# A change to a kernel

A Trainium2 kernel in raw Bass. Each change is traced through the code before it is run; then its result is given, and at the end why.

## The inputs

From the reference program:

~~~python
kernel_name = 'mk_metaformer_d4_conv_nchw384_r4_38385e'
~~~

The reference program's inputs, by name, type and shape:

~~~text
x: float32 [16, 96, 16, 16]
L0_conv_w_large: float32 [96, 1, 13, 13]
L0_conv_w_small: float32 [96, 1, 3, 3]
L0_conv_g_l: float32 [96]
L0_conv_b_l: float32 [96]
L0_conv_m_l: float32 [96]
L0_conv_v_l: float32 [96]
L0_conv_g_s: float32 [96]
L0_conv_b_s: float32 [96]
L0_conv_m_s: float32 [96]
L0_conv_v_s: float32 [96]
L0_conv_g_i: float32 [96]
L0_conv_b_i: float32 [96]
L0_conv_m_i: float32 [96]
L0_conv_v_i: float32 [96]
L0_ffn_gate_w: float32 [96, 4]
L0_ffn_gate_b: float32 [4]
L0_ffn_w1: float32 [4, 96, 384]
L0_ffn_b1: float32 [4, 384]
L0_ffn_w2: float32 [4, 384, 96]
L0_ffn_b2: float32 [4, 96]
L1_conv_Wq: float32 [96, 24]
L1_conv_q_scale: float32 [96]
L1_conv_q_bias: float32 [96]
L1_conv_Wk: float32 [96, 96]
L1_conv_k_scale: float32 [96]
L1_conv_k_bias: float32 [96]
L1_conv_Wv: float32 [192, 96]
L1_conv_v_scale: float32 [192]
L1_conv_v_bias: float32 [192]
L1_conv_Wp: float32 [24, 192]
L1_conv_p_scale: float32 [24]
L1_conv_p_bias: float32 [24]
L1_conv_Wo: float32 [96, 24]
L1_conv_o_scale: float32 [96]
L1_conv_o_bias: float32 [96]
L1_ffn_gate_w: float32 [96, 4]
L1_ffn_gate_b: float32 [4]
L1_ffn_w1: float32 [4, 96, 384]
L1_ffn_b1: float32 [4, 384]
L1_ffn_w2: float32 [4, 384, 96]
L1_ffn_b2: float32 [4, 96]
L2_conv_w_v: float32 [96, 1, 3, 3]
L2_conv_b_v: float32 [96]
L2_conv_w_q: float32 [96, 1, 3, 3]
L2_conv_b_q: float32 [96]
L2_conv_w_k: float32 [96, 1, 3, 3]
L2_conv_b_k: float32 [96]
L2_conv_w_off1: float32 [96, 1, 3, 3]
L2_conv_b_off1: float32 [96]
L2_conv_ln_g: float32 [96]
L2_conv_ln_b: float32 [96]
L2_conv_w_off2: float32 [2, 96]
L2_conv_w_out: float32 [96, 96]
L2_ffn_gate_w: float32 [96, 4]
L2_ffn_gate_b: float32 [4]
L2_ffn_w1: float32 [4, 96, 384]
L2_ffn_b1: float32 [4, 384]
L2_ffn_w2: float32 [4, 384, 96]
L2_ffn_b2: float32 [4, 96]
L3_conv_wq_dw: float32 [96, 1, 3, 3]
L3_conv_wq_bn_g: float32 [96]
L3_conv_wq_bn_b: float32 [96]
L3_conv_wq_bn_m: float32 [96]
L3_conv_wq_bn_v: float32 [96]
L3_conv_wq_pw: float32 [128, 96]
L3_conv_wkv_dw: float32 [96, 1, 3, 3]
L3_conv_wkv_bn_g: float32 [96]
L3_conv_wkv_bn_b: float32 [96]
L3_conv_wkv_bn_m: float32 [96]
L3_conv_wkv_bn_v: float32 [96]
L3_conv_wkv_pw: float32 [256, 96]
L3_conv_wo: float32 [96, 128]
L3_conv_bo: float32 [96]
L3_ffn_W1: float32 [384, 96]
L3_ffn_b1: float32 [384]
L3_ffn_W2: float32 [96, 384]
L3_ffn_b2: float32 [96]
~~~

## The kernel

This version passes the check below. Parts that the changes do not touch are left out, as marked.

~~~python
from contextlib import ExitStack
import numpy as np
import concourse.bass as bass
from concourse import mybir
F32 = mybir.dt.float32
F32R = mybir.dt.float32r
ALU = mybir.AluOpType
ACT = mybir.ActivationFunctionType
AX = mybir.AxisListType
P = 128
C = 96
CB = C + 1
NI = 16
SIDE = 16
PIX = SIDE * SIDE
NT = NI * PIX // P
HALF = C // 2
KL, KS = 13, 3
GC = P // SIDE
NG = C // GC
NE, HID = 4, 4 * C
# ... lines 22 to 24 left out
HEADS, KD, DH = 6, 16, 32
DS = C // 4
SG = HEADS // 2
# ... lines 28 to 31 left out
BN_EPS = 1e-5
def wait(eng, sem, count):
    if isinstance(count, int) and count <= 0:
        return
    eng.wait_ge(sem, count)
class Chain:
    def __init__(self, eng, sem, start=0):
        self.eng, self.sem, self.start, self.n = eng, sem, start, 0
    def sync(self, ins):
        ins.then_inc(self.sem, 1)
        self.n += 1
        self.eng.wait_ge(self.sem, self.start + self.n)
def stay_awake(pe, bank, ident, count):
    for _ in range(count):
        pe.matmul(bank[:, 0:P], ident[:, :], ident[:, :], start=True, stop=True)
def layernorm_stats(dve, chain, tiles, stats, mean, var, eps, rows=P):
    n = len(tiles)
    for j, tile in enumerate(tiles):
        last = dve.bn_stats(stats[0:rows, j, :], tile)
# ... lines 51 to 58 left out
def layernorm_apply(dve, chain, tiles, outs, stats, mean, rstd, rows=P):
# ... lines 60 to 64 left out
        last = dve.tensor_scalar(out, tile, mean[0:rows, j:j + 1], rstd[0:rows, j:j + 1],
                                 ALU.subtract, ALU.mult)
    return last
class Scope:
    def __init__(self, nc, ctx, tag):
        self.nc, self.ctx, self.tag = nc, ctx, tag
    def sb(self, name, shape, dtype=F32):
        return self.ctx.enter_context(self.nc.sbuf_tensor(f"{self.tag}_{name}", shape, dtype))
    def psum(self, name, shape):
        return self.ctx.enter_context(self.nc.psum_tensor(f"{self.tag}_{name}", shape, F32))
    def sem(self, name):
        return self.nc.alloc_semaphore(name=f"{self.tag}_{name}")
QUANT = ("l3_w1", "l3_w2")
# ... lines 78 to 84 stand in the diff
def load_weights(sp, T, A):
    load_expert_weights(sp, T, A, 0)
    for name in QUANT:
        sp.dma_start(T[name][tuple(slice(None) for _ in T[name].shape)], A[name]).then_inc(T["quant_in"], 16)
def load_late(sp, T, A, lo, hi):
# ... lines 90 to 96 stand in the diff
    def __init__(self, s, T, bank):
        self.T, self.bank = T, bank
        self.w1, self.w2 = T["l3_w1"], T["l3_w2"]
        self.w2f = self.w2[:, :, :].rearrange("p k c -> p (k c)")
        self.ones = s.sb("ones", [P, P])
# ... lines 102 to 104 left out
        self.rs_done, self.mu_in, self.centred, self.signs = (
            s.sem(n) for n in ("rs_done", "mu_in", "centred", "signs"))
# ... lines 107 to 109 left out
        T, rs, mu = self.T, self.rs, self.mu
# ... lines 111 to 151 left out
def l0_conv(nc, T, A):
    with ExitStack() as ctx:
# ... lines 154 to 158 left out
        xn = s.sb("xn", [P, 2, C, SIDE])
# ... lines 160 to 163 left out
        bn = s.sb("bn", [P, 4, 3, NG])
        inv = s.sb("inv", [P, 3, NG])
        shift = s.sb("shift", [P, 3, NG])
# ... lines 167 to 169 left out
        mhalf = s.sb("mhalf", [P, 3 * NG])
        stats = s.sb("stats", [P, NT, 6])
        mean = s.sb("mean", [P, NT])
        var = s.sb("var", [P, NT])
        rstd = s.sb("rstd", [P, NT])
        conv = s.sb("conv", [P, 2, PIX])
        back = x0[:, :, :].rearrange("p (h x) c -> p h x c", h=2)
        tp = [s.psum(f"tp{i}", [P, 512]) for i in range(2)]
# ... lines 178 to 187 left out
        dve_step, band_done, full_done, last_done, xn_done = (s.sem(n) for n in
            ("dve_step", "band_done", "full_done", "last_done", "xn_done"))
        shifted = [s.sem(f"shifted{n}") for n in range(2)]
        turned, xt_done, conv_done, conv_out, back_done, back_out = (s.sem(n) for n in
            ("turned", "xt_done", "conv_done", "conv_out", "back_done", "back_out"))
        work = WeightWork(s, T, tp[0])
        F = T["front"].begin(s, T, 0, front_tp, None)
        block = ctx.enter_context(nc.Block())
# ... lines 196 to 202 left out
        def _(sp):
            for h in range(2):
                half = slice(h * SIDE, (h + 1) * SIDE)
                sp.dma_start(x0[:, half, :], A["x_rows"][:, half, :]).then_inc(x0_in[h], 16)
            sp.dma_start(T["ident"][:, :], A["ident"]).then_inc(ident_in, 16)
            sp.wait_ge(w_in, 64)
            load_weights(sp, T, A)
            flat = xt[:, :, :, :].rearrange("p g i r -> p (g i r)")
            each, size, count = 2 * NI * (SIDE + 1), len(LATE), NG - TWICE
            sp.wait_ge(pads, 2)
            for n in range(count):
                g = TWICE + n
                sp.wait_ge(xt_done, g + 1)
                sp.dma_start(flat[UPPER, each * g:each * (g + 1) - 1], flat[LOWER, each * g + 1:each * (g + 1)]
                             ).then_inc(shifted[n % 2], 16)
                load_late(sp, T, A, size * n // count, size * (n + 1) // count)
# ... lines 219 to 255 left out
            def tokens_out(g):
                act.wait_ge(turned, g + 1)
                image = tp[g % 2][:, :].rearrange("p (a i r) -> p (a i) r", a=2, r=SIDE)
                x = xt[:, 2 * g:2 * g + 2, :, :].rearrange("p a i r -> p (a i) r")
                last = act.activation(x[LOWER, :, 1:SIDE + 1], image[LOWER, :, :], ACT.Copy)
                if g < TWICE:
                    last = act.activation(x[UPPER, :, 0:SIDE], image[UPPER, :, :], ACT.Copy)
                last.then_inc(xt_done, 1)
# ... lines 264 to 398 left out
            def turn(g):
                pe.wait_ge(xn_done, next(c for c in range(len(CHUNKS)) if CHUNKS[c] >= GC * (g + 1)))
                if g >= 2:
                    pe.wait_ge(xt_done, g - 1)
                for a in range(2):
                    for h in range(2):
                        x = xn[:, h, GC * g + HC * a:GC * g + HC * (a + 1), :].rearrange("p c x -> p (c x)")
                        for rows in (LOWER, UPPER) if g < TWICE else (LOWER,):
                            last = pe.matmul(tp[g % 2][rows, (2 * a + h) * P:(2 * a + h + 1) * P], x, ident[:, :],
                                             start=True, stop=True)
                last.then_inc(turned, 1)
# ... lines 410 to 457 left out
    half = slice(h * NT // 2, (h + 1) * NT // 2)
    rows = T["scratch"][h * (NI // 2) * PIX:(h + 1) * (NI // 2) * PIX, :]
# ... lines 460 to 478 left out
        last = dve.tensor_tensor(ge[:, d - 1, :, 0:NE - d], prob[:, :, 0:NE - d], prob[:, :, d:NE], ALU.is_ge)
# ... lines 480 to 482 left out
        last = dve.tensor_tensor(rank[:, :, d:NE], rank[:, :, d:NE], ahead, ALU.add)
# ... lines 484 to 498 left out
        self.xn = s.sb("xn", [P, GT, C])
# ... lines 500 to 502 left out
        self.stats = s.sb("stats", [P, GT, 6])
        self.mean, self.var, self.rstd, self.mhalf, self.smax = (s.sb(n, [P, GT]) for n in
                                                                 ("mean", "var", "rstd", "mhalf", "smax"))
# ... lines 506 to 510 left out
        self.T, self.tp, self.gp = T, tp, gp
        self.w1, _, self.gw, _ = T["moe"][layer]
# ... lines 513 to 515 left out
            s.sem(f"front_{n}") for n in ("consts", "var_done", "rstd_done", "xn_done", "turned", "xt_done", "xl_done", "w_high",
                                          "w_low", "gates_in", "gates_read", "logit_done", "exp_done"))
# ... lines 518 to 579 left out
    d, m, v, st = N.diff[:, part], N.mean[:, part], N.var[:, part], N.stats[:, part, :]
# ... lines 581 to 587 left out
class SecondFront:
# ... lines 589 to 594 left out
        self.xn = s.sb("xn", [P, 2, 2, P])
# ... lines 596 to 599 left out
        self.stats = s.sb("stats", [P, NT, 6])
        self.diff, self.mean, self.var, self.rstd, self.mhalf = (s.sb(n, [P, NT]) for n in
                                                                 ("diff", "mean", "var", "rstd", "mhalf"))
    def begin(self, s, T, tp, bank):
        self.T, self.tp, self.bank = T, tp, bank
        (self.consts, self.var_done, self.rstd_done, self.xn_in, self.xn_done, self.turned, self.x_high, self.xl_done,
         self.w_high, self.w2_in, self.scaled, self.step) = (
            s.sem(f"next_{n}") for n in ("consts", "var_done", "rstd_done", "xn_in", "xn_done", "turned", "x_high",
                                         "xl_done", "w_high", "w2_in", "scaled", "step"))
        return self
    def pool_weights(self, pool):
        T, xn = self.T, self.xn
        wpt, sp_ = T["l1_wpt"], T["l1_sp"]
        chain = Chain(pool, self.consts)
# ... lines 614 to 620 left out
        T = self.T
        wqk, wv, wx, wo = T["l1_wqk"], T["l1_wv"], T["l1_wx"], T["l1_wo"]
# ... lines 623 to 630 left out
        xn, xi, xs, xl = self.xn, self.xi, self.xs, self.xl
# ... lines 632 to 656 left out
        wx, wqk, bank = self.T["l1_wx"], self.T["l1_wqk"], self.bank
# ... lines 658 to 670 left out
    def pe_weights(self, pe):
        wpt, wo, bank = self.T["l1_wpt"], self.T["l1_wo"], self.bank
# ... lines 673 to 686 left out
class ThirdFront:
    def __init__(self, nc, ctx):
        s = Scope(nc, ctx, "third")
        self.wst = s.sb("wst", [C, 3, SG * KS, DH])
        self.st = s.sb("st", [C, 2, SG, 2 * PAD, PAD])
        self.xn = s.sb("xn", [P, 2, 4, C])
        self.xp = s.sb("xp", [C, 2, 2 * PAD, PAD])
        self.stats = s.sb("stats", [P, NT, 6])
        self.diff, self.mean, self.var, self.rstd, self.mhalf = (s.sb(n, [P, NT]) for n in
                                                                 ("diff", "mean", "var", "rstd", "mhalf"))
    def begin(self, s, T, tp, bank):
        self.T, self.tp = T, tp
        self.consts, self.var_done, self.rstd_done, self.xn_done, self.turned, self.padded, self.step = (
            s.sem(f"next_{n}") for n in ("consts", "var_done", "rstd_done", "xn_done", "turned", "padded", "step"))
        return self
    def make_taps(self, eng, w):
        shape = [C, SG * KS, DH]
        return eng.tensor_tensor(self.wst[:, w, :, :], self.T["l2_unit"][:, :].unsqueeze(1).broadcast_to(shape),
                                 self.T["l2_stap"][:, w, :].unsqueeze(2).broadcast_to(shape), ALU.mult)
    def stack(self, sp, p, stacked):
        for g in range(SG):
            for r in range(KS):
                sp.dma_start(self.st[DH * r:DH * (r + 1), p % 2, g, 0:PAD + SIDE, :],
                             self.xp[DH * g:DH * (g + 1), p % 2, r:r + PAD + SIDE, :]).then_inc(stacked, 16)
    def sp_tokens(self, sp):
        sp.wait_ge(self.padded, 1)
        self.stack(sp, 0, self.T["stacked"])
# ... lines 714 to 752 left out
    def act_tokens(self, act):
        act.wait_ge(self.consts, 2)
        act.wait_ge(self.turned, 1)
        act.activation(self.xp[:, 0, :, :].rearrange("c (i y) x -> c i y x", i=2)[:, :, 1:SIDE + 1, 1:SIDE + 1],
                       self.tp[0:C, :].rearrange("c (i y x) -> c i y x", i=2, x=SIDE), ACT.Copy
                       ).then_inc(self.padded, 1)
class FourthFront:
    def __init__(self, nc, ctx):
# ... lines 761 to 767 stand in the diff
        self.stats = s.sb("stats", [P, NT, 6])
        self.diff, self.mean, self.var, self.rstd, self.mhalf = (s.sb(n, [P, NT]) for n in
# ... lines 770 to 783 stand in the diff
        chain.sync(pool.tensor_scalar(shift[:, :], bn[:, 3, :], BN_EPS, None, ALU.add))
        chain.sync(pool.tensor_tensor(inv[:, :], shift[:, :], self.mhalf[0:C, 0:2], ALU.pow))
# ... lines 786 to 795 stand in the diff
        for part in (slice(0, GT), slice(GT, NT - GT)):
            pool.tensor_tensor(self.rstd[:, part], self.var[:, part], self.mhalf[:, part], ALU.pow
                               ).then_inc(self.rstd_done, 1)
# ... lines 799 to 802 left out
    def dve_sums(self, dve, chain, g):
        chain.sync(self.dve_group(dve, g))
        token_moments(dve, chain, self, 0, NT - GT, 1e-6).then_inc(self.var_done, 1)
    def dve_tokens(self, dve, chain):
        dve.wait_ge(self.rstd_done, 1)
        for n in range(4):
            ins = dve.tensor_scalar(self.xn[:, n // 2, n % 2, :], self.T["X"][:, n, :], self.mean[:, n:n + 1],
                                    self.rstd[:, n:n + 1], ALU.subtract, ALU.mult)
        ins.then_inc(self.xn_done, 1)
# ... lines 812 to 818 stand in the diff
            ins = pe.transpose(self.tp[0:C, t * P:(t + 1) * P], self.xn[:, 0, t, :], self.T["ident"][:, :])
        ins.then_inc(self.turned, 1)
    def pe_weights(self, pe):
        pe.wait_ge(self.folded, 1)
        pe.matmul(self.bank[0:C, 0:C], self.T["l3_wvt"][:, :], self.T["l3_wo"][:, :], start=True, stop=True)
        pe.matmul(self.bank[:, C:C + 1], self.T["l3_wq"][:, :], self.shift[:, 0:1], start=True, stop=True
                  ).then_inc(self.vw_in, 1)
# ... lines 826 to 828 left out
        pass
    def act_tokens(self, act):
# ... lines 831 to 837 stand in the diff
    w1h, w1l, xn, xt, xh, xl, gate = F.w1h, F.w1l, F.xn, F.xt, F.xh, F.xl, F.gate
    STEPS = NT // GT
    UPS = 4
    with ExitStack() as ctx:
# ... lines 842 to 844 left out
        tp = s.psum("tp", [P, 512])
# ... lines 846 to 857 left out
        block = ctx.enter_context(nc.Block())
# ... lines 859 to 864 left out
        if layer == 0:
            @block.sync
            def _(sp):
                for n in range(1, 3):
                    load_expert_weights(sp, T, A, n)
                for h in range(2):
                    half = slice(h * NT // 2, (h + 1) * NT // 2)
                    rows = T["scratch"][h * (NI // 2) * PIX:(h + 1) * (NI // 2) * PIX, :]
                    sp.wait_ge(added, NE * STEPS // 2 * (h + 1))
# ... lines 874 to 880 stand in the diff
        @block.gpsimd
        def _(pool):
            if layer == 0:
# ... lines 884 to 886 left out
            def rstd_of(g):
                pool.wait_ge(var_done, g)
                pool.tensor_tensor(F.rstd[:, :], F.var[:, :], F.mhalf[:, :], ALU.pow).then_inc(rstd_done, 1)
# ... lines 890 to 904 left out
        def _(dve):
            STATS, APPLY, GATES = 4, 2, 15
            EACH = STATS + APPLY + GATES + 2 * NE
# ... lines 908 to 937 left out
            def step(g, p, last):
# ... lines 939 to 1001 left out
            def turn(g):
                wait(pe, xn_done, g)
                wait(pe, xt_done, g - 1)
                for j in range(GT):
                    last = pe.transpose(tp[0:C, j * P:(j + 1) * P], xn[:, j, :], ident[:, :])
                last.then_inc(turned, 1)
# ... lines 1008 to 1060 left out
def l1_attention(nc, T, A):
    X, ident = T["X"], T["ident"]
    H, NB = HEADS, NI
    VW, VWIDE = DH + 1, 2 * DH
    RX, RQ, RV, RX2 = L1_RX, 3, L1_RV, 2
    NM = 8
    with ExitStack() as ctx:
        s = Scope(nc, ctx, "l1c")
        wv, wx, low = (T[f"l1_{n}"] for n in ("wv", "wx", "low"))
        B = T["second"]
        selr, wh, wl, w2, xn, xi, xs, xl, vs, nmax = (B.selr, B.wh, B.wl, B.w2, B.xn, B.xi, B.xs, B.xl, B.vs, B.nmax)
        stats, diff, mean, var, rstd, mhalf = B.stats, B.diff, B.mean, B.var, B.rstd, B.mhalf
# ... lines 1073 to 1089 left out
        S = {n: s.sem(n) for n in names}
        F = T["front"].begin(s, T, 1, m1, m1[:, 0:GT * NE])
        block = ctx.enter_context(nc.Block())
# ... lines 1093 to 1096 left out
        def _(sp):
            reread_half(sp, T, 1)
        def live(b):
            return 0 <= b < NB
# ... lines 1101 to 1109 left out
                pool.tensor_tensor(rstd[:, part], var[:, part], mhalf[:, part], ALU.pow).then_inc(S["rstd_done"], 1)
# ... lines 1111 to 1113 left out
                pool.tensor_copy(xn[:, b % 2, :, C:CT], xn[:, b % 2, :, C - DS:C]).then_inc(S["xn_done"], 1)
# ... lines 1115 to 1121 left out
            pool.sem_inc(S["xn_done"], BEGUN)
# ... lines 1123 to 1153 left out
                dve.sem_inc(S["var_done"], 1)
            def ln_apply(b):
                wait(dve, S["rstd_done"], (2 * b >= FIRST) + (2 * b >= FIRST + EIGHT))
                wait(dve, S["tok_in"], b - 1)
                for t in range(2):
                    n = 2 * b + t
                    last = dve.tensor_scalar(xn[:, b % 2, t, 0:C], X[:, n, :], mean[:, n:n + 1], rstd[:, n:n + 1],
                                             ALU.subtract, ALU.mult)
                last.then_inc(S["xn_in"], 1)
# ... lines 1163 to 1246 left out
            def tokens_out(b):
                wait(act, S["tok_in"], b + 1)
                wait(act, S["unit_in"], 3 * (b - RX2 + 1))
                wait(act, S["y_in"], b - RX + 1)
                act.activation(xs[:, b % RX2, :], m3[:, 0:PIX], ACT.Copy)
                act.activation(xi[:, b % RX, :], m3[:, 0:PIX], ACT.Copy).then_inc(S["x_high"], 1)
# ... lines 1253 to 1449 left out
PAD = SIDE + 2
L2_LN_EPS = 1e-5
L2_SCALE = HC2 ** -0.5
def l2_conv(nc, T, A):
    X, ident = T["X"], T["ident"]
    TAPS = KS * KS
# ... lines 1456 to 1458 left out
    ROWS = PAD + SIDE
    BATCHES = ((0, NT - GT), (NT - GT, NT))
    B = T["third"]
    wst, st, xn, xp, stats, diff, mean, var, rstd, mhalf = (B.wst, B.st, B.xn, B.xp, B.stats, B.diff, B.mean, B.var,
                                                            B.rstd, B.mhalf)
    stacked, EACH = T["stacked"], 16 * SG * KS
    with ExitStack() as ctx:
        s = Scope(nc, ctx, "l2c")
        taps, bias, lnp, woff, og, coord, mask, mask2, wout = (
            T[f"l2_{n}"] for n in ("taps", "bias", "lnp", "woff", "ref", "coord", "mask", "mask2", "wout"))
# ... lines 1469 to 1487 left out
        tp, qp, ky, fp, vp, vb, mix0, mix1 = (s.psum(n, [P, 512]) for n in
                                              ("tp", "qp", "ky", "fp", "vp", "vb", "mix0", "mix1"))
# ... lines 1490 to 1497 left out
        S = {n: s.sem(n) for n in names}
        F = T["front"].begin(s, T, 2, tp, tp[:, 0:GT * NE])
        block = ctx.enter_context(nc.Block())
        def live(p):
            return 0 <= p < NP
# ... lines 1503 to 1507 left out
        def _(sp):
            for p in range(1, NP):
                wait(sp, S["xp_done"], p + 1)
                wait(sp, S["q_in"], p - 1)
                B.stack(sp, p, stacked)
# ... lines 1513 to 1517 left out
                pool.tensor_tensor(rstd[:, part], var[:, part], mhalf[:, part], ALU.pow).then_inc(S["rstd_done"], 1)
# ... lines 1519 to 1658 left out
            def tokens_out(p):
                wait(act, S["turned"], p + 1)
                wait(act, stacked, EACH * (p - 1))
                wait(act, S["val_done"], p - 1)
                act.activation(images(p)[:, :, 1:SIDE + 1, 1:SIDE + 1],
                               tp[0:C, :].rearrange("c (i y x) -> c i y x", i=2, x=SIDE), ACT.Copy
                               ).then_inc(S["xp_done"], 1)
            def first_tap(p):
                wait(act, S["xp_done"], p + 1)
                wait(act, S["vt_in"], p - 1)
                act.activation(val[:, p % 2, :, :], xp[:, p % 2, 0:ROWS, 0:SIDE],
                               ACT.Identity, scale=taps[:, 3, 0:1], bias=bias[:, 3:4]).then_inc(S["tap_done"], 1)
# ... lines 1671 to 1679 left out
            def queries_out(p):
                wait(act, S["q_in"], p + 1)
                wait(act, S["at_in"], 2 * (p - 1))
                act.activation(q[:, p % 2, :, :].rearrange("c i n -> c (i n)"), qp[0:C, :], ACT.Identity,
                               bias=bias[:, 0:1]).then_inc(S["q_out"], 1)
# ... lines 1685 to 1737 left out
        def _(pe):
            def turn(p):
                wait(pe, S["xn_done"], p + 1)
                wait(pe, S["xp_done"], p)
                for t in range(4):
                    ins = pe.transpose(tp[0:C, t * P:(t + 1) * P], xn[:, p % 2, t, :], ident[:, :])
                ins.then_inc(S["turned"], 1)
            def conv(out, w, p, stride, lo, hi):
                o = out.rearrange("c (i y x) -> c i y x", i=2, x=SIDE // stride)
                for dx in range(lo, hi):
                    for g in range(SG):
                        ins = pe.matmul(o[DH * g:DH * (g + 1)], wst[:, w, KS * g + dx, :],
                                        stacks(p)[:, g, :, 0:SIDE:stride, dx:dx + SIDE:stride],
                                        start=(dx == 0), stop=(dx == KS - 1))
                return ins
# ... lines 1753 to 1804 left out
            def outputs(p, i):
                wait(pe, S["vb_out"], 2 * p + i + 1)
                wait(pe, S["at_out"], 2 * p + i + 1)
                for j in range(4):
                    for g in range(N3):
                        cols = slice(HC2 * g, HC2 * (g + 1))
# ... lines 1811 to 1863 left out
INNER = L3H * L3D
# ... lines 1865 to 1878 left out
    chain.sync(dve.tensor_tensor(v, v, d, ALU.add))
def normalise_tile(eng, N, out, X, n):
# ... lines 1881 to 1899 stand in the diff
        dv = s.sb("dv", [P, 2, 2, INNER])
        dsum = s.sb("dsum", [P, NI, 2, L3H])
        dtot = s.sb("dtot", [P, 1])
        ktv = s.sb("ktv", [INNER, INNER])
# ... lines 1904 to 1910 stand in the diff
        S = {n: s.sem(n) for n in names}
# ... lines 1912 to 1921 stand in the diff
            def add_bias(b):
                wait(pool, S["xn_done"], b + 1)
                x = X[:, 2 * b:2 * b + 2, :]
                pool.tensor_tensor(x, x, bo[:, :].unsqueeze(1).broadcast_to([P, 2, C]), ALU.add
                                   ).then_inc(S["bias_done"], 1)
# ... lines 1927 to 1954 left out
        def _(dve):
# ... lines 1956 to 1970 left out
            def ln_apply(b):
                wait(dve, S["rstd_done"], 1 if 2 * b >= FIRST else 0)
                wait(dve, S["turned"], b - 1)
                for t in range(2):
                    n = 2 * b + t
                    last = dve.tensor_scalar(xn[:, b % 2, t, :], X[:, n, :], mean[:, n:n + 1], rstd[:, n:n + 1],
                                             ALU.subtract, ALU.mult)
                last.then_inc(S["xn_done"], 1)
            def diagonal(b):
                wait(dve, S["qt_in"], b + 1)
                wait(dve, S["kv_out"], b + 1)
                chain.sync(dve.tensor_tensor(prod[:, :, :], qt[:, 0:2 * INNER].rearrange("p (t c) -> p t c", t=2),
                                             kv[:, 2 * b:2 * b + 2, 0:INNER], ALU.mult))
                dve.sem_inc(S["qt_out"], 1)
# ... lines 1985 to 1999 stand in the diff
                wait(dve, S["z_in"], b)
                dve.tensor_tensor(ktv[:, :].rearrange("p (h d) -> p h d", d=L3D),
                                  pp[:, 0:INNER].rearrange("p (h d) -> p h d", d=L3D),
                                  mask[:, :].unsqueeze(2).broadcast_to([INNER, L3H, L3D]), ALU.mult
                                  ).then_inc(S["ktv_out"], 1)
            def output(b):
                wait(dve, S["y_in"], b + 1)
                wait(dve, S["bias_done"], b + 1)
                x = X[:, 2 * b:2 * b + 2, :].rearrange("p t c -> p (t c)")
                dve.tensor_tensor(x, yp[:, 0:2 * C], x, ALU.add).then_inc(S["y_out"], 1)
            N = T["norm"]
            def add_m0(lo, hi):
# ... lines 2012 to 2026 stand in the diff
                    ln_stats(FIRST, NT)
                if live(st):
                    mask_ktv(st)
                if st == NI - 1:
                    dve.wait_ge(S["d_done"], NI)
                    dve.tensor_reduce(dtot[:, :], dsum[:, :, :, :].rearrange("p b t h -> p (b t h)"), AX.X, ALU.add
                                      ).then_inc(S["tot_done"], 1)
                if st == NI:
                    dve.wait_ge(S["m0_in"], 1)
                    chain.sync(dve.tensor_scalar(m0[:, :], tp[:, 0:1], L3_SCALE, None, ALU.mult))
                    dve.wait_ge(S["bias_done"], NI)
# ... lines 2038 to 2054 left out
            dve.wait_ge(S["y_out"], NI)
            add_m0(NT - 2, NT)
        @block.scalar
# ... lines 2058 to 2078 stand in the diff
                    ins = act.activation(kv[:, 2 * b + t, :], bank[:, 0:VW], ACT.Copy)
                ins.then_inc(S["kv_out"], 1)
            def heads_out(b):
                wait(act, S["z_in"], b + 1)
                wait(act, S["y_in"], b)
                act.activation(zt[:, :], zp[:, 0:PIX], ACT.Copy, scale=L3_SCALE).then_inc(S["zt_out"], 1)
# ... lines 2085 to 2099 stand in the diff
                wait(pe, S["xn_done"], b + 1)
                wait(pe, S["xp_done"], b)
# ... lines 2102 to 2116 stand in the diff
                for t in range(2):
                    ins = pe.transpose(qt[:, t * INNER:(t + 1) * INNER], q[:, b % 2, t * P:(t + 1) * P], ident[:, :])
                ins.then_inc(S["qt_in"], 1)
# ... lines 2120 to 2125 stand in the diff
            def keys_by_values(b):
                wait(pe, S["kv_out"], b + 1)
# ... lines 2128 to 2132 left out
            def heads(b):
                wait(pe, S["ktv_out"], b + 1)
# ... lines 2135 to 2140 stand in the diff
                                    stop=(t == 1))
                ins.then_inc(S["z_in"], 1)
            def project(b):
                wait(pe, S["zt_out"], b + 1)
                wait(pe, S["y_out"], b)
                for t in range(2):
# ... lines 2147 to 2164 stand in the diff
                if st == NI - 1:
                    pe.wait_ge(S["tot_done"], 1)
                    pe.wait_ge(S["xp_done"], NI)
                    pe.matmul(tp[:, 0:1], ones[:, :], dtot[:, :], start=True, stop=True).then_inc(S["m0_in"], 1)
            stay_awake(pe, qp, ident, 20)
def l3_ffn(nc, T, A, out):
# ... lines 2171 to 2173 left out
    UPS = 3
    QT = QG * TG
    with ExitStack() as ctx:
# ... lines 2177 to 2179 left out
        N = T["norm"]
        kv, m0, xn = T["l3_kv"], T["l3_m0"], N["xn"]
        VW = slice(2 * INNER, 2 * INNER + C)
# ... lines 2183 to 2201 left out
        block = ctx.enter_context(nc.Block())
# ... lines 2203 to 2205 left out
        def _(sp):
            sp.dma_start(out[:, QT:NT, :], X[:, QT:NT, :]).then_inc(S["tail"], 16)
            for g in range(QG):
                sp.wait_ge(S["y_done"], g + 1)
                sp.dma_start(out[:, TG * g:TG * (g + 1), :], y[:, g % 2, :, :]).then_inc(S[f"stored{g % 2}"], 16)
            sp.wait_ge(S["tail"], 16)
            sp.wait_ge(S["stored0"], 16 * ((QG + 1) // 2))
            sp.wait_ge(S["stored1"], 16 * (QG // 2))
        @block.gpsimd
        def _(pool):
            for g in range(2, QG):
                part = slice(TG * g, TG * (g + 1))
                pool.wait_ge(S["var_done"], g - 1)
                pool.tensor_tensor(N["rstd"][:, part], N["var"][:, part], N["mhalf"][:, part], ALU.pow
                                   ).then_inc(S["pow_done"], 1)
                pool.wait_ge(S["pow_done"], g - 1)
                pool.tensor_tensor(N["shift"][:, part], N["shift"][:, part], N["rstd"][:, part], ALU.mult
                                   ).then_inc(S["rstd_done"], 1)
        @block.vector
        def _(dve):
# ... lines 2226 to 2317 left out
        def _(act):
            def normalise(g):
                wait(act, S["rstd_done"], g - 1)
                wait(act, S["turned"], g - 1)
                for j in range(TG):
                    n = TG * g + j
                    ins = act.activation(xn[:, g % 2, j, :], X[:, n, :], ACT.Identity, scale=N["rstd"][:, n:n + 1],
                                         bias=N["shift"][:, n:n + 1])
                ins.then_inc(S["xn_done"], 1)
            def tokens_out(g):
                wait(act, S["turned"], g + 1)
                wait(act, S["up_in"], MS * (g - 1))
                act.activation(xt[0:C, g % 2, 0:512], tp[0][0:C, :], ACT.Copy)
                act.activation(xt[0:C, g % 2, 512:TOKS], tp[1][0:C, 0:TB], ACT.Copy).then_inc(S["xt_done"], 1)
# ... lines 2332 to 2355 left out
        def _(pe):
# ... lines 2357 to 2363 left out
            def turn(g):
                wait(pe, S["xn_done"], g)
                wait(pe, S["xt_done"], g)
                for j in range(TG):
                    ins = pe.transpose(tp[j // 4][0:C, (j % 4) * P:(j % 4 + 1) * P], xn[:, g % 2, j, :], ident[:, :])
                ins.then_inc(S["turned"], 1)
# ... lines 2370 to 2409 left out
def build(nc, A, out):
    with ExitStack() as ctx:
        s = Scope(nc, ctx, "all")
        T = {"X": s.sb("X", [P, NT, C]), "ident": s.sb("ident", [P, P])}
        T["scratch"] = nc.dram_tensor("conv_scratch", [NT * P, C], F32).ap()
        T["moe"] = [(s.sb(f"w1_{n}", [CB, NE * KC, P]), s.sb(f"w2_{n}", [P, NE * KC, C]),
# ... lines 2416 to 2424 stand in the diff
        before = nc.snapshot_sems()
        T["front"] = ExpertFront(nc, ctx)
# ... lines 2427 to 2448 left out
def layouts(v):
# ... lines 2450 to 2465 left out
    def by_pairs(a, first):
        k = a.shape[2]
        out = np.zeros((2, P // 2, 2 * NG, (first + k + 1) // 2, SIDE), f)
        halves = np.transpose(a.reshape(2, P // 2, NG, k, SIDE), (1, 2, 0, 3, 4)).reshape(P // 2, 2 * NG, k, SIDE)
# ... lines 2470 to 2474 left out
    bn = np.stack([np.stack([v[f"L0_conv_{a}_{b}"] for b in "lsi"]) for a in "gbmv"])
    bn = np.transpose(bn.reshape(4, 3, NG, GC), (3, 0, 1, 2))
# ... lines 2477 to 2487 left out
    def stacked(w):
# ... lines 2489 to 2493 left out
    def rows(w, bias):
# ... lines 2495 to 2498 left out
    wq, wk = rows(c["Wq"].T, c["q_bias"]), rows(c["Wk"].T, c["k_bias"])
    wq[C:CT] = wq[C - DS:C]
    A["l1_wqk"] = stacked(np.stack([wq, wk], axis=1))
    scale = np.ones((P, 2, HEADS * KD), f)
# ... lines 2503 to 2524 left out
    stap = np.stack([c[f"w_{k}"].reshape(SG, DH, KS, KS) for k in kinds[0:3]])
    A["l2_stap"] = np.transpose(stap, (3, 2, 0, 1, 4)).reshape(C, 3, SG * KS)
    A["l2_unit"] = np.tile(np.eye(DH, dtype=f), (KS, 1))
# ... lines 2528 to 2537 left out
    A["l2_coord"] = ((SIDE - 1) / 2 - np.stack([px, py, py + SIDE // 2], axis=1)).astype(f)
    A["l2_mask"] = (np.arange(C)[:, None] // (C // NH2) == np.arange(NH2)[None]).astype(f)
# ... lines 2540 to 2546 stand in the diff
    A["l3_wvt"] = c["wkv_pw"][INNER:]
    A["l3_bo"] = np.broadcast_to(c["bo"][None], (P, C))
    A["l3_mask"] = np.repeat(np.eye(L3H, dtype=f), L3D, axis=0)
# ... lines 2550 to 2563 left out
~~~

## The check

Each version is built for the chip and then run in the instruction-level simulator with its race detector on. The run must end, and the outputs must be finite and agree with the reference within bounds. A version can fail by a data race, a semaphore race, a deadlock, NaN or inf, wrong values, a read of memory that it has not written, or a refusal by the build. The simulator fills memory that was never written with NaN and refuses most reads of bytes that still belong to an earlier tile.

## Change 1, to the kernel above

~~~diff
--- before.py
+++ after.py
@@ -78,7 +78,7 @@
 LATE = ("l3_b2", "l1_wqk", "l1_sqk", "l1_wv", "l1_sv", "l1_wpt", "l1_sp", "l1_wo", "l1_wx", "l1_so",
         "l1_low", "l1_sel", "l2_taps", "l2_bias", "l2_lnp", "l2_woff", "l2_ref", "l2_coord", "l2_mask", "l2_mask2",
         "l2_wout", "l2_stap", "l2_unit",
-        "l3_taps", "l3_bn", "l3_wq", "l3_wkv", "l3_wvt", "l3_wo", "l3_bo", "l3_mask")
+        "l3_stap", "l3_sbn", "l3_bn", "l3_wq", "l3_wkv", "l3_wvt", "l3_wo", "l3_bo", "l3_mask")
 def load_expert_weights(sp, T, A, n):
     for t, name in zip(T["moe"][n], ("w1", "w2", "gw", "b2")):
         sp.dma_start(t[tuple(slice(None) for _ in t.shape)], A[f"{name}_{n}"]).then_inc(T["moe_in"][n], 16)
@@ -90,7 +90,7 @@
     for name in LATE[lo:hi]:
         t = T[name]
         if name == "l3_wkv":
-            sp.dma_start(t[:, 0:2 * INNER], A[name]).then_inc(T["late_in"], 16)
+            sp.dma_start(t[0:C, 0:2 * INNER], A[name]).then_inc(T["late_in"], 16)
         else:
             sp.dma_start(t[tuple(slice(None) for _ in t.shape)], A[name]).then_inc(T["late_in"], 16)
 class WeightWork:
@@ -761,7 +761,9 @@
         s = Scope(nc, ctx, "fourth")
         self.inv = s.sb("inv", [C, 2])
         self.shift = s.sb("shift", [C, 2])
-        self.wqt = s.sb("wqt", [C, KS * KS, INNER])
+        self.sinv = s.sb("sinv", [C, 2, SG])
+        self.wst = s.sb("wst", [C, SG, KS, 2, DH])
+        self.st = s.sb("st", [C, 2, SG, SIDE, PAD])
         self.cq = s.sb("cq", [INNER, 1])
         self.xn = s.sb("xn", [P, 2, 2, C])
         self.xp = s.sb("xp", [C, 2, PAD, PAD])
@@ -770,14 +772,21 @@
                                                                  ("diff", "mean", "var", "rstd", "mhalf"))
     def begin(self, s, T, tp, bank):
         self.T, self.tp, self.bank = T, tp, bank
-        (self.consts, self.var_done, self.rstd_done, self.xn_done, self.turned, self.folded, self.vw_in, self.step) = (
-            s.sem(f"next_{n}") for n in ("consts", "var_done", "rstd_done", "xn_done", "turned", "folded", "vw_in",
-                                         "step"))
+        (self.consts, self.var_done, self.rstd_done, self.xn_done, self.turned, self.folded, self.vw_in, self.padded,
+         self.step) = (s.sem(f"next_{n}") for n in ("consts", "var_done", "rstd_done", "xn_done", "turned", "folded",
+                                                    "vw_in", "padded", "step"))
         return self
+    def stack(self, sp, b, stacked):
+        for g in range(SG):
+            for r in range(KS):
+                sp.dma_start(self.st[DH * r:DH * (r + 1), b % 2, g, :, :],
+                             self.xp[DH * g:DH * (g + 1), b % 2, r:r + SIDE, :]).then_inc(stacked, 16)
+    def sp_tokens(self, sp):
+        sp.wait_ge(self.padded, 1)
+        self.stack(sp, 0, self.T["stacked3"][0])
     def pool_weights(self, pool):
-        taps, bn, wq = self.T["l3_taps"], self.T["l3_bn"], self.T["l3_wq"]
-        inv, shift = self.inv, self.shift
-        TAPS = KS * KS
+        taps, sbn, bn = self.T["l3_stap"], self.T["l3_sbn"], self.T["l3_bn"]
+        inv, sinv, shift = self.inv, self.sinv, self.shift
         chain = Chain(pool, self.consts)
         pool.memset(self.mhalf[:, :], -0.5)
         chain.sync(pool.memset(self.xp[:, :, :, :], 0.0))
@@ -786,10 +795,20 @@
         chain.sync(pool.tensor_tensor(inv[:, :], inv[:, :], bn[:, 0, :], ALU.mult))
         chain.sync(pool.tensor_tensor(shift[:, :], bn[:, 2, :], inv[:, :], ALU.mult))
         pool.tensor_tensor(shift[:, :], bn[:, 1, :], shift[:, :], ALU.subtract)
-        chain.sync(pool.tensor_tensor(taps[:, :, :], taps[:, :, :], inv[:, :].unsqueeze(2).broadcast_to([C, 2, TAPS]),
-                                      ALU.mult))
-        chain.sync(pool.tensor_tensor(self.wqt[:, :, :], wq[:, :].unsqueeze(1).broadcast_to([C, TAPS, INNER]),
-                                      taps[:, 0, :].unsqueeze(2).broadcast_to([C, TAPS, INNER]), ALU.mult))
+        chain.sync(pool.tensor_scalar(sbn[:, 1, :, :], sbn[:, 1, :, :], BN_EPS, None, ALU.add))
+        halves = self.mhalf[0:C, 0:2 * SG].rearrange("p (k g) -> p k g", k=2)
+        chain.sync(pool.tensor_tensor(sinv[:, :, :], sbn[:, 1, :, :], halves, ALU.pow))
+        chain.sync(pool.tensor_tensor(sinv[:, :, :], sinv[:, :, :], sbn[:, 0, :, :], ALU.mult))
+        for kind in range(2):
+            t = taps[:, kind, :].rearrange("p (g x) -> p g x", g=SG)
+            last = pool.tensor_tensor(t, t, sinv[:, kind, :].unsqueeze(2).broadcast_to([C, SG, KS]), ALU.mult)
+        chain.sync(last)
+        for kind in range(2):
+            shape = [C, SG * KS, DH]
+            last = pool.tensor_tensor(self.wst[:, :, :, kind, :].rearrange("p g x m -> p (g x) m"),
+                                      self.T["l2_unit"][:, :].unsqueeze(1).broadcast_to(shape),
+                                      taps[:, kind, :].unsqueeze(2).broadcast_to(shape), ALU.mult)
+        chain.sync(last)
         pool.sem_inc(self.folded, 1)
     def pool_rstd(self, pool):
         pool.wait_ge(self.var_done, 1)
@@ -812,7 +831,7 @@
     def dve_weights(self, dve, chain):
         dve.wait_ge(self.vw_in, 1)
         dve.tensor_copy(self.cq[:, :], self.bank[:, C:C + 1])
-        dve.tensor_copy(self.T["l3_wkv"][:, 2 * INNER:2 * INNER + C], self.bank[0:C, 0:C])
+        dve.tensor_copy(self.T["l3_wkv"][0:C, 2 * INNER:2 * INNER + C], self.bank[0:C, 0:C])
     def pe_turn(self, pe):
         pe.wait_ge(self.xn_done, 1)
         for t in range(2):
@@ -831,7 +850,7 @@
         act.wait_ge(self.folded, 1)
         act.wait_ge(self.turned, 1)
         act.activation(self.xp[:, 0, 1:SIDE + 1, 1:SIDE + 1],
-                       self.tp[0:C, 0:PIX].rearrange("c (y x) -> c y x", x=SIDE), ACT.Copy)
+                       self.tp[0:C, 0:PIX].rearrange("c (y x) -> c y x", x=SIDE), ACT.Copy).then_inc(self.padded, 1)
 def moe(nc, T, A, layer, follow=None):
     w1, w2, gw, b2 = T["moe"][layer]
     X, ident, F = T["X"], T["ident"], T["front"]
@@ -874,7 +893,7 @@
                     sp.dma_start(rows.rearrange("(p x) c -> p x c", x=SIDE), X[:, half, :]).then_inc(T["stored"][h], 16)
                     if h == 0:
                         reread_half(sp, T, h)
-        if layer == 1:
+        if layer > 0:
             @block.sync
             def _(sp):
                 follow.sp_tokens(sp)
@@ -1881,19 +1900,20 @@
     return eng.tensor_scalar(out, X[:, n, :], N["mean"][:, n:n + 1], N["rstd"][:, n:n + 1], ALU.subtract, ALU.mult)
 def l3_conv(nc, T, A):
     X, ident = T["X"], T["ident"]
-    TAPS = KS * KS
     VW = INNER + INNER + C
     FIRST = NT - GT
     with ExitStack() as ctx:
         s = Scope(nc, ctx, "l3c")
-        taps, bn, wq, wkv, wvt, wo, bo, mask = (T[f"l3_{n}"] for n in
-                                                ("taps", "bn", "wq", "wkv", "wvt", "wo", "bo", "mask"))
+        wq, wkv, wo, bo, mask = (T[f"l3_{n}"] for n in ("wq", "wkv", "wo", "bo", "mask"))
         B = T["fourth"]
-        shift, wqt, cq, xn, xp, stats, diff, mean, var, rstd, mhalf = (
-            B.shift, B.wqt, B.cq, B.xn, B.xp, B.stats, B.diff, B.mean, B.var, B.rstd, B.mhalf)
+        shift, wst, sx, cq, xn, xp, stats, diff, mean, var, rstd, mhalf = (
+            B.shift, B.wst, B.st, B.cq, B.xn, B.xp, B.stats, B.diff, B.mean, B.var, B.rstd, B.mhalf)
+        stacked, EACH = T["stacked3"], 16 * SG * KS
+        HALF, HP = 2 * DH, PIX // 2
         ones = s.sb("ones", [P, P])
         minus = s.sb("minus", [P, P])
-        ykv = s.sb("ykv", [C, 2, PIX])
+        ykv = s.sb("ykv", [CB, 2, PIX])
+        yq = s.sb("yq", [C, 2, PIX])
         q = s.sb("q", [INNER, 2, PIX])
         kv, m0 = T["l3_kv"], T["l3_m0"]
         prod = s.sb("prod", [P, 2, INNER])
@@ -1904,7 +1924,8 @@
         zt = s.sb("zt", [INNER, PIX])
         tp, qp, qt, kv0, kv1, pp, zp, yp = (s.psum(n, [P, 512]) for n in
                                             ("tp", "qp", "qt", "kv0", "kv1", "pp", "zp", "yp"))
-        names = ("consts", "bias_done", "tap_done",
+        pw = zp[:, PIX:2 * PIX]
+        names = ("consts", "bias_done", "conv_in", "yq_done", "row_in", "row_done",
                  "var_done", "rstd_done", "dve_step", "xn_done", "turned", "xp_done", "ykv_done", "q_in", "q_out",
                  "qt_in", "qt_out", "d_done", "dv_done", "kv_in", "kv_out", "ktv_in", "ktv_out", "z_in", "zt_out",
                  "y_in", "y_out", "tot_done", "m0_in", "first_var", "first_rstd")
@@ -1912,10 +1933,24 @@
         block = ctx.enter_context(nc.Block())
         def live(b):
             return 0 <= b < NI
+        def places(kind):
+            for half in range(2):
+                rows = slice(HALF * half + DH * kind, HALF * half + DH * (kind + 1))
+                yield rows, slice(0, PIX), slice(DH * half, DH * (half + 1)), slice(0, PIX)
+                yield rows, slice(PIX, PIX + HP), slice(2 * DH, C), slice(HP * half, HP * (half + 1))
+        @block.sync
+        def _(sp):
+            for b in range(1, NI):
+                wait(sp, S["xp_done"], b + 1)
+                wait(sp, S["conv_in"], b - 1)
+                B.stack(sp, b, stacked[b % 2])
         @block.gpsimd
         def _(pool):
             N = T["norm"]
-            pool.memset(ones[:, :], 1.0)
+            pool.memset(ones[:, :], 1.0).then_inc(S["row_done"], 1)
+            pool.wait_ge(S["row_done"], 1)
+            pool.memset(ykv[C:CB, :, :], 1.0).then_inc(S["row_done"], 1)
+            pool.wait_ge(S["row_done"], 2)
             def rstd_of(n, part):
                 pool.wait_ge(S["var_done"], n)
                 pool.tensor_tensor(rstd[:, part], var[:, part], mhalf[:, part], ALU.pow).then_inc(S["rstd_done"], 1)
@@ -1985,15 +2020,11 @@
                 dve.tensor_reduce(dsum[:, b, :, :].rearrange("p t h -> p (t h)"),
                                   prod[:, :, :].rearrange("p t (h d) -> p (t h) d", d=L3D), AX.X, ALU.add
                                   ).then_inc(S["d_done"], 1)
-            def conv_kv(b):
-                wait(dve, S["tap_done"], b + 1)
-                y3 = ykv[:, b % 2, :].rearrange("c (y x) -> c y x", x=SIDE)
-                for t in range(1, TAPS):
-                    image = xp[:, b % 2, t // KS:t // KS + SIDE, t % KS:t % KS + SIDE]
-                    ins = dve.scalar_tensor_tensor(out=y3, in0=image, scalar=taps[:, 1, t:t + 1], in1=y3,
-                                                   op0=ALU.mult, op1=ALU.add)
-                    if t < TAPS - 1:
-                        chain.sync(ins)
+            def kv_taps_out(b):
+                wait(dve, S["conv_in"], b + 1)
+                wait(dve, S["kv_in"], b - 1)
+                for rows, cols, chans, pixels in places(1):
+                    ins = dve.tensor_copy(ykv[chans, b % 2, pixels], qp[rows, cols])
                 ins.then_inc(S["ykv_done"], 1)
             def mask_ktv(b):
                 wait(dve, S["ktv_in"], b + 1)
@@ -2012,15 +2043,18 @@
                 chain.sync(dve.scalar_tensor_tensor(out=X[:, lo:hi, :], in0=kv[:, lo:hi, 2 * INNER:VW],
                                                     scalar=m0[:, 0:1], in1=X[:, lo:hi, :], op0=ALU.mult, op1=ALU.add))
             dve.sem_inc(S["xn_done"], 2)
+            dve.wait_ge(S["row_in"], 1)
+            dve.wait_ge(S["row_done"], 2)
+            dve.tensor_copy(wkv[C:CB, :], pp[0:1, 0:VW]).then_inc(S["row_done"], 1)
             for st in range(-2, NI + 2):
                 if live(st - 2):
                     output(st - 2)
-                if live(st + 3) and st + 3 > 1:
-                    ln_apply(st + 3)
+                if live(st + 4):
+                    ln_apply(st + 4)
                 if live(st):
                     diagonal(st)
                 if live(st + 1):
-                    conv_kv(st + 1)
+                    kv_taps_out(st + 1)
                 if st == -1:
                     dve.tensor_scalar(minus[:, :], ident[:, :], -1.0, None, ALU.mult).then_inc(S["consts"], 1)
                 if st == 3:
@@ -2058,21 +2092,21 @@
         def _(act):
             def tokens_out(b):
                 wait(act, S["turned"], b + 1)
-                wait(act, S["q_in"], b - 1)
-                wait(act, S["ykv_done"], b - 1)
+                wait(act, stacked[b % 2], EACH * (b // 2))
                 act.activation(xp[:, b % 2, 1:SIDE + 1, 1:SIDE + 1],
                                tp[0:C, 0:PIX].rearrange("c (y x) -> c y x", x=SIDE), ACT.Copy
                                ).then_inc(S["xp_done"], 1)
-            def first_tap(b):
-                wait(act, S["xp_done"], b + 1)
-                wait(act, S["kv_in"], b - 1)
-                act.activation(ykv[:, b % 2, :].rearrange("c (y x) -> c y x", x=SIDE), xp[:, b % 2, 0:SIDE, 0:SIDE],
-                               ACT.Identity, scale=taps[:, 1, 0:1], bias=shift[:, 1:2]).then_inc(S["tap_done"], 1)
+            def q_taps_out(b):
+                wait(act, S["conv_in"], b + 1)
+                wait(act, S["q_in"], b - 1)
+                for rows, cols, chans, pixels in places(0):
+                    ins = act.activation(yq[chans, b % 2, pixels], qp[rows, cols], ACT.Copy)
+                ins.then_inc(S["yq_done"], 1)
             def queries_out(b):
                 wait(act, S["q_in"], b + 1)
                 wait(act, S["z_in"], b - 1)
                 wait(act, S["qt_in"], b - 1)
-                act.activation(q[:, b % 2, :], qp[:, 0:PIX], ACT.Identity, bias=cq[:, 0:1]).then_inc(S["q_out"], 1)
+                act.activation(q[:, b % 2, :], pw, ACT.Identity, bias=cq[:, 0:1]).then_inc(S["q_out"], 1)
             def kv_out(b):
                 wait(act, S["kv_in"], b + 1)
                 for t, bank in enumerate((kv0, kv1)):
@@ -2085,15 +2119,14 @@
             act.sem_inc(S["xp_done"], 1)
             for st in range(-2, NI + 1):
                 if live(st):
+                    queries_out(st)
                     kv_out(st)
-                if live(st + 2) and st + 2 > 0:
-                    tokens_out(st + 2)
+                if live(st + 1):
+                    q_taps_out(st + 1)
+                if live(st + 3) and st + 3 > 0:
+                    tokens_out(st + 3)
                 if live(st - 1):
                     heads_out(st - 1)
-                if live(st + 2):
-                    first_tap(st + 2)
-                if live(st + 1):
-                    queries_out(st + 1)
         @block.tensor
         def _(pe):
             def turn(b):
@@ -2102,15 +2135,25 @@
                 for t in range(2):
                     ins = pe.transpose(tp[0:C, t * P:(t + 1) * P], xn[:, b % 2, t, :], ident[:, :])
                 ins.then_inc(S["turned"], 1)
-            def conv_q(b):
-                wait(pe, S["xp_done"], b + 1)
+            def conv(b):
+                wait(pe, stacked[b % 2], EACH * (b // 2 + 1))
+                wait(pe, S["yq_done"], b)
+                wait(pe, S["ykv_done"], b)
+                for third in range(2):
+                    for dx in range(KS):
+                        for half in range(2):
+                            g = 2 if third else half
+                            cols, lines = ((slice(PIX, PIX + HP), slice(SIDE // 2 * half, SIDE // 2 * (half + 1)))
+                                           if third else (slice(0, PIX), slice(0, SIDE)))
+                            o = qp[HALF * half:HALF * (half + 1), cols].rearrange("c (y x) -> c y x", x=SIDE)
+                            ins = pe.matmul(o, wst[:, g, dx, :, :].rearrange("p k m -> p (k m)"),
+                                            sx[:, b % 2, g, lines, dx:dx + SIDE], start=(dx == 0), stop=(dx == KS - 1))
+                ins.then_inc(S["conv_in"], 1)
+            def queries(b):
+                wait(pe, S["yq_done"], b + 1)
                 wait(pe, S["q_out"], b)
-                o = qp[:, 0:PIX].rearrange("c (y x) -> c y x", x=SIDE)
-                for t in range(TAPS):
-                    dy, dx = t // KS, t % KS
-                    ins = pe.matmul(o, wqt[:, t, :], xp[:, b % 2, dy:dy + SIDE, dx:dx + SIDE],
-                                    start=(t == 0), stop=(t == TAPS - 1))
-                ins.then_inc(S["q_in"], 1)
+                wait(pe, S["zt_out"], b - 1)
+                pe.matmul(pw, wq[:, :], yq[:, b % 2, :], start=True, stop=True).then_inc(S["q_in"], 1)
             def turn_queries(b):
                 wait(pe, S["q_out"], b + 1)
                 wait(pe, S["qt_out"], b)
@@ -2120,6 +2163,7 @@
             def keys_values(b):
                 wait(pe, S["ykv_done"], b + 1)
                 wait(pe, S["kv_out"], b)
+                wait(pe, S["row_done"], 3)
                 for t, bank in enumerate((kv0, kv1)):
                     ins = pe.matmul(bank[:, 0:VW], ykv[:, b % 2, t * P:(t + 1) * P], wkv[:, :], start=True, stop=True)
                 ins.then_inc(S["kv_in"], 1)
@@ -2135,6 +2179,7 @@
                 wait(pe, S["dv_done"], b + 1)
                 wait(pe, S["consts"], 1)
                 wait(pe, S["zt_out"], b)
+                wait(pe, S["q_out"], min(b + 2, NI))
                 pe.matmul(zp[:, 0:PIX], ktv[:, :], q[:, b % 2, :], start=True, stop=False)
                 for t in range(2):
                     ins = pe.matmul(zp[:, t * P:(t + 1) * P], dv[:, b % 2, t, :], minus[:, :], start=False,
@@ -2147,18 +2192,19 @@
                     ins = pe.matmul(yp[:, t * C:(t + 1) * C], zt[:, t * P:(t + 1) * P], wo[:, :], start=True, stop=True)
                 ins.then_inc(S["y_in"], 1)
             pe.sem_inc(S["turned"], 1)
+            pe.matmul(pp[0:1, 0:VW], shift[:, 1:2], wkv[0:C, :], start=True, stop=True).then_inc(S["row_in"], 1)
             for st in range(-2, NI + 1):
                 if live(st):
+                    queries(st)
                     keys_values(st)
-                if live(st + 2) and st + 2 > 0:
-                    turn(st + 2)
+                if live(st + 1):
+                    conv(st + 1)
+                if live(st + 3) and st + 3 > 0:
+                    turn(st + 3)
+                if live(st - 1):
+                    heads(st - 1)
                 if live(st):
                     turn_queries(st)
-                if live(st - 1):
-                    heads(st - 1)
-                if live(st + 1):
-                    conv_q(st + 1)
-                if live(st):
                     keys_by_values(st)
                 if live(st - 1):
                     project(st - 1)
@@ -2416,9 +2462,10 @@
                      s.sb(f"gw_{n}", [CB, NE]), s.sb(f"b2_{n}", [P, NE, C])) for n in range(3)]
         for name in QUANT + LATE:
             shape = list(A[name].shape)
-            T[name] = s.sb(name, [C, 2 * INNER + C] if name == "l3_wkv" else shape)
+            T[name] = s.sb(name, [CB, 2 * INNER + C] if name == "l3_wkv" else shape)
         T["quant_in"], T["late_in"] = s.sem("quant_in"), s.sem("late_in")
         T["stacked"] = s.sem("stacked")
+        T["stacked3"] = [s.sem(f"stacked3{n}") for n in range(2)]
         T["stored"] = [s.sem(f"stored{h}") for h in range(2)]
         T["reread"] = [s.sem(f"reread{h}") for h in range(2)]
         T["moe_in"] = [s.sem(f"moe_in{n}") for n in range(3)]
@@ -2540,7 +2587,10 @@
     A["l2_mask2"] = (np.arange(HG * KP)[:, None] // KP == np.arange(C)[None] % HC2 // (HC2 // HG)).astype(f)
     A["l2_wout"] = c["w_out"].T
     c = {k[8:]: a for k, a in v.items() if k.startswith("L3_conv_")}
-    A["l3_taps"] = np.stack([c["wq_dw"].reshape(C, KS * KS), c["wkv_dw"].reshape(C, KS * KS)], axis=1)
+    stap = np.stack([c[f"{w}_dw"].reshape(SG, DH, KS, KS) for w in ("wq", "wkv")])
+    A["l3_stap"] = np.transpose(stap, (3, 2, 0, 1, 4)).reshape(C, 2, SG * KS)
+    sbn = np.stack([np.stack([c[f"{w}_bn_{a}"].reshape(SG, DH) for w in ("wq", "wkv")]) for a in "gv"])
+    A["l3_sbn"] = np.tile(np.transpose(sbn, (3, 0, 1, 2)), (KS, 1, 1, 1))
     A["l3_bn"] = np.transpose(np.stack([np.stack([c[f"{w}_bn_{a}"] for w in ("wq", "wkv")]) for a in "gbmv"]),
                               (2, 0, 1))
     A["l3_wq"], A["l3_wkv"], A["l3_wo"] = c["wq_pw"].T, c["wkv_pw"].T, c["wo"].T
~~~

### Trace

1. The hunks, in order.
- `LATE` loses `l3_taps` and gains `l3_stap` and `l3_sbn`. The `l3_wkv` load writes rows 0:C.
- `FourthFront` drops `wqt`. It gains `sinv`, `wst`, `st`, semaphore `padded`, `stack` and `sp_tokens`.
- `pool_weights` builds `wst` from scaled taps. `dve_weights` writes wkv rows 0:C. `act_tokens` increments `padded`.
- `moe` runs `sp_tokens` for layers above 0.
- `l3_conv` gets `stacked3`, `yq`, `ykv` with 97 rows, `pw` (the upper half of bank `zp`), a sync block and memsets. `kv_taps_out`, `q_taps_out`, `conv`, `queries` and a bias-row matmul in `pp` are new, and the loop orders change.
- `build` gives `l3_wkv` CB rows and allocates `stacked3`. `layouts` makes the two new arrays.

2. Layouts. `stap` is (kind, g, c, ky, kx). Transpose (3,2,0,1,4) gives (ky, c, kind, g, kx), reshaped to [96,2,9]. `sbn` goes from (a, kind, g, c) to (c, a, kind, g), tiled three times to [96,2,2,3], so index 1 on axis 1 is the variance. Both match their uses.

3. `pool_weights`. `halves` is mhalf[0:96, 0:6] viewed as [96,2,3], within NT = 32 columns. For fixed kind, `wst` has g stride 192 and x stride 64, and 3*64 = 192, so "(g x)" merges. The two operands broadcast to [96,9,32]. Each dependent step is behind `chain.sync`, and `folded` follows the last. `l2_unit` has the (ky, c) row layout and no printed line alters it. The number of `consts` increments changed; the printed `act_tokens` and `pe_weights` wait on `folded`, so nothing printed depends on it.

4. Convolution values. `stack` puts xp[32g+c, y+r, :] at partition 32r+c of `st`, each copy [32,16,18] on both sides. With `wst`, output row 32*kind+m is the sum over r and dx of tap times xp[32g+m, y+r, x+dx]. `conv` writes rows 64*half..+64: columns 0:256 for g = half, columns 256:384 for g = 2 with eight lines per half. `places` reads rows 64*half+32*kind, sending columns 0:256 to channels 32*half and 256:384 to channels 64:96, pixels 128*half. These agree.

5. Do the start flags destroy a sum? By the Trainium skill's PSUM page, a first matmul clears bits over the whole bank in its quadrants. Halves 0 and 1 use disjoint quadrants, and the `third` group starts only after dx = 2 of the first groups. Finished data stays. In `zp`, `queries` clears bits, but PE issues all three `heads` matmuls together, so no group is open.

6. ScalarE and VectorE both read `qp` after `conv_in`. Is that a bank conflict? Kind 0 reads partitions 0:32 and 64:96, kind 1 reads 32:64 and 96:128. The same page says different quadrants of a bank may be accessed at once, so this is clean. The next `conv(b)` waits for `yq_done` b and `ykv_done` b.

7. Shared bank `zp`. At step b, PE has issued heads 0..b-2, and `queries(b)` waits `zt_out` b-1, hence all were read. `heads(b)` runs at step b+1 after queries 0..b+1 and waits `q_out` min(b+2,16). For b = 0 that is 2, for b = 7 it is 9, for b = 15 it is 16. PE therefore never writes while ScalarE reads the bank.

8. DMA counts. EACH = 16*9 = 144. Batch 0 goes on `stacked3[0]` in the moe block after `padded`, and `act_tokens` waits on `folded` before writing, so the zero borders are there. In l3, b = 1 waits `xp_done` 2; b = 2 waits `xp_done` 3 and `conv_in` 1. `conv(0)` had waited for 144, so batches 0 and 2 never overlap on one semaphore. b = 15 waits `xp_done` 16 and `conv_in` 14, and `conv(15)` waits 144*8 = 1152. `tokens_out(2)` waits 144 before overwriting xp[0]; `tokens_out(15)` waits 144*7. The full multiple is demanded each time, as the skill's DMA page requires.

9. Double buffers. `q_taps_out(b)` waits `q_in` b-1, so queries(b-2) has read `yq`. `kv_taps_out(b)` waits `kv_in` b-1. `ln_apply(b)` waits `turned` b-1; at step -2 b = 2 needs 1, given by `pe.sem_inc`. Its `rstd` columns come from the previous block, as they did when this ran at step -1 with no wait on them.

10. Is there a cycle? Step -2: PE turns 1 (xn_done 2, xp_done 1 preset), ACT copies token 1. Step -1: `conv(0)` needs 144 from the front, DVE and ACT empty `qp`; `turn(2)` needs xn_done 3 from DVE step -2. Step 7: queries(7) needs q_taps_out(7) of ACT step 6; conv(8) needs stack(8), whose tokens were copied at ACT step 5; turn(10) needs ln_apply(10) of DVE step 6; heads(6) needs queries_out(7), the first ACT item of the step, and `ktv_out` 7 from DVE step 6. `diagonal(7)` needs turn_queries(7), which needs q_out 8. `mask_ktv(7)` needs heads(6), issued earlier. Step 16: on PE and ACT, heads(15), heads_out, project remain. No cycle among printed waits.

11. Bias row. INNER is 128, since `cq` takes all rows of `bank`, so VW = 352 fp32, within one bank. `shift[:,1:2]` times wkv[0:C,:] gives the product the old additive shift contributed. wkv columns 256:352 come from `dve_weights` in the earlier block. Does the earlier PE read have an order? `cq`, written beside them, was already read by ACT in this block with no semaphore from DVE, so the block boundary supplies it. DVE copies pp row 0 to wkv row 96 after `row_in` and `row_done` 2. PE waits `row_done` 3 in `keys_values`, before any `keys_by_values` overwrites `pp`. The pool increments 1 and 2 are serialised, and the ykv memset on row 96 is ordered through them.

12. Removed waits. `conv_kv` took its chain syncs along. Of the printed remaining DVE dependencies, three carry their own: the reduce's read of `prod` is synced, `dtot` waits `d_done`, add_m0 waits `y_out`. `xp` is now read only by DMA in this block, so dropping the `q_in` and `ykv_done` waits is covered by `stacked`.

13. Legality. Partition starts are 0, 32, 64 or 96, and those other than 0 have spans of 32, 64 or 1. Matmul output at 64 with 64 rows is a valid column position, and K = 96 or 97 starts at 0. Pool touches SBUF only. Space: `wst` 2304 + `st` 6912 + `yq` 2048, less `wqt` 4608, is about +6.7 KB per partition; the total cannot be formed because many allocations are left out.

14. Weighing. No fault follows from the printed lines. The riskiest access is the shared `zp` bank, closed by `wait(pe, S["q_out"], min(b + 2, NI))` and `wait(pe, S["zt_out"], b - 1)`. What remains is unseen `late_in` waits and SBUF space. The forecast is a pass.

Verdict before the run: it passes the check (chance of passing: 85 in 100).

### Result

The version passed the check. It also gave the right result on a Trainium2 chip.

## Why change 1 passed

A near version failed with a data race:

~~~text
PsumBankConflict: PSUM bank conflict (core 0): PE WRITE(l3c_qt) and the earlier DVE READ(l3c_qt) both use PSUM bank 2, partitions 0-31, and nothing orders them: the earlier instruction is DVE instruction #2492 and engine PE is only synchronized with DVE instructions through #2488.
Prior Instruction I-11518 : DVE TensorTensor wait:S[l3c_kv_out]>=1 out=[dt.float32@l3c_prod_set:[[256, 128], [1, 256]]] in=[dt.float32@l3c_qt_set:[[512, 128], [1, 256]], dt.float32@l3_kv_set:[[11264, 128], [352, 2], [1, 128]]] op=AluOpType.mult  update:S[l3c_dve_step]++1
[cut]
~~~

From that version to this one:

~~~diff
--- before.py
+++ after.py
@@ -1925,5 +1925,5 @@
         tp, qp, qt, kv0, kv1, pp, zp, yp = (s.psum(n, [P, 512]) for n in
                                             ("tp", "qp", "qt", "kv0", "kv1", "pp", "zp", "yp"))
-        pw = qt[:, 2 * INNER:2 * INNER + PIX]
+        pw = zp[:, PIX:2 * PIX]
         names = ("consts", "bias_done", "conv_in", "yq_done", "row_in", "row_done",
                  "var_done", "rstd_done", "dve_step", "xn_done", "turned", "xp_done", "ykv_done", "q_in", "q_out",
@@ -2153,4 +2153,5 @@
                 wait(pe, S["yq_done"], b + 1)
                 wait(pe, S["q_out"], b)
+                wait(pe, S["zt_out"], b - 1)
                 pe.matmul(pw, wq[:, :], yq[:, b % 2, :], start=True, stop=True).then_inc(S["q_in"], 1)
             def turn_queries(b):
@@ -2179,4 +2180,5 @@
                 wait(pe, S["consts"], 1)
                 wait(pe, S["zt_out"], b)
+                wait(pe, S["q_out"], min(b + 2, NI))
                 pe.matmul(zp[:, 0:PIX], ktv[:, :], q[:, b % 2, :], start=True, stop=False)
                 for t in range(2):
~~~

PE issues `queries(b)` one step before `heads(b)`, and ahead of `turn_queries(b)` in its own step, so the bank that holds `pw` decides the case. In the near version, `pw = qt[:, 2 * INNER:2 * INNER + PIX]` shared bank `qt` with `turn_queries`. The message shows a DVE multiply reading the first 256 columns of `l3c_qt` after `l3c_kv_out` reached 1, which is `diagonal(0)`. The PE write is `queries(1)`: it is the first PE write to `qt` after `turn_queries(0)`, and `queries` waited only for `yq_done` and `q_out`, which ScalarE raises, whereas `turn_queries` waits for `qt_out`. The columns are disjoint, but the bank is the same. The message and the Trainium skill's PSUM page give the rule: two engines on one bank and quadrant must be ordered, whatever the columns.

Now `pw = zp[:, PIX:2 * PIX]`, and no printed DVE instruction touches `zp`; its printed parties are PE and ACT. At `queries(b)`, PE has issued `heads` through b-2, and `wait(pe, S["zt_out"], b - 1)` covers ACT's reads of them. At `heads(b)`, PE has issued `queries` through b+1, and `wait(pe, S["q_out"], min(b + 2, NI))` covers those reads: 2 for b = 0, 16 for b = 15. Moving `pw` without these two waits was not run. By the code, the wait in `heads` is the one that is needed, because nothing else printed orders `heads(b)` after `queries_out(b + 1)`; the wait in `queries` repeats what `project(b - 2)`, issued earlier on PE, has already waited for.

The trace in hindsight. The forecast was right. Step 7 decided it, and step 14 named the same bank and the same two waits as the riskiest access. Recounted: `EACH` 16*9 = 144, 1152 for `conv(15)`, `VW` 352 (also in the message), growth from `wst`, `st`, `yq` and the dropped `wqt` 2304 + 6912 + 2048 - 4608 = 6656 bytes. Steps 13 and 14 left SBUF space and the `late_in` waits open because lines are left out; step 11 inferred the block boundary's order. The pass settles these for the simulator, and the correct chip result agrees. The trace did not mention that `zp` has no DVE reader in the printed lines, which is what removes the near version's conflict.

To carry over. When a new matmul output is placed in the free columns of a PSUM bank already in use, list every engine that reads or writes any column of that bank. For each PE write, check, in the loop's real issue order, that every read or write of the same bank and quadrant by another engine is ordered with it: either PE's waits up to that write cover the access, or the access waits for this write too.
